# A change to a kernel

A Trainium2 kernel in raw Bass. Each change is traced through the code before it is run; then its result is given, and at the end why.

## The inputs

From the reference program:

~~~python
kernel_name = 'mk_prb_d2_jaxref_r8_1ff470'
~~~

The reference program's inputs, by name, type and shape:

~~~text
L0_attn_x: float32 [32, 256, 128]
L0_attn_Wq: float32 [128, 128]
L0_attn_bq: float32 [128]
L0_attn_Wk: float32 [128, 128]
L0_attn_bk: float32 [128]
L0_attn_Wv: float32 [128, 128]
L0_attn_bv: float32 [128]
L0_attn_Wo: float32 [128, 128]
L0_attn_bo: float32 [128]
L0_attn_g: float32 [16]
L0_attn_Wg1: float32 [64, 128]
L0_attn_bg1: float32 [64]
L0_attn_Wg2: float32 [16, 64]
L0_attn_bg2: float32 [16]
L0_ffn_Wr1: float32 [128, 32]
L0_ffn_br1: float32 [32]
L0_ffn_Wr2: float32 [32, 8]
L0_ffn_br2: float32 [8]
L0_ffn_Ws1: float32 [128, 512]
L0_ffn_bs1: float32 [512]
L0_ffn_Ws2: float32 [512, 128]
L0_ffn_bs2: float32 [128]
L0_ffn_We1: float32 [8, 128, 512]
L0_ffn_be1: float32 [8, 512]
L0_ffn_We2: float32 [8, 512, 128]
L0_ffn_be2: float32 [8, 128]
L1_attn_A_re: float32 [128, 64]
L1_attn_A_im: float32 [128, 64]
L1_attn_log_dt: float32 [128]
L1_attn_C_re: float32 [128, 64]
L1_attn_C_im: float32 [128, 64]
L1_attn_D: float32 [128]
L1_attn_W_out: float32 [128, 256]
L1_attn_b_out: float32 [256]
L1_attn_gamma: float32 [128]
L1_attn_beta: float32 [128]
L1_ffn_attn_nw: float32 [128]
L1_ffn_attn_nb: float32 [128]
L1_ffn_wg: float32 [128, 8]
L1_ffn_inter_w: float32 [8, 128, 512]
L1_ffn_inter_b: float32 [8, 512]
L1_ffn_output_w: float32 [8, 512, 128]
L1_ffn_output_b: float32 [8, 128]
L1_ffn_res_inter_w: float32 [128, 512]
L1_ffn_res_inter_b: float32 [512]
L1_ffn_res_output_w: float32 [512, 128]
L1_ffn_res_output_b: float32 [128]
L1_ffn_res_coef: float32 [128, 2]
~~~

## The kernel

This version passes the check below. Parts that the changes do not touch are left out, as marked.

~~~python
from contextlib import ExitStack, contextmanager
import numpy as np
import concourse.bass as bass
from concourse import mybir
F32 = mybir.dt.float32
F16 = mybir.dt.float16
ALU = mybir.AluOpType
ACT = mybir.ActivationFunctionType
AX = mybir.AxisListType
P = 128
B, T, D = 32, 256, 128
TOKENS = B * T
TILES = TOKENS // P
H, DK = 16, 8
HG = 64
E = 8
EA = E + 1
INTER = 512
KI = INTER // P
# ... lines 20 to 22 left out
GROUP = 4
GROUPS = TILES // GROUP
GN = GROUP * P
# ... lines 26 to 28 left out
LOW = 16
CH = 8
LEAD = 3
KPAD = P + T
WCOLS = E + 2
LOT = 256
# ... lines 35 to 40 stand in the diff
P_OUT = P_BIAS + KI
PACK = P_OUT + D
ROW_ID, ROW_DW, ROW_W2, ROW_E1 = D, D + 1, D + 2, D + 3
ROW = D + 4
# ... lines 45 to 49 left out
C_ID, C_TRI, C_JREV, C_LAG, C_MASK = 0, 128, 256, 264, 296
# ... lines 51 to 56 left out
R_END = R_BO + D
class Chain:
    def __init__(self, engine, sem, first=0):
        self.engine, self.sem, self.first, self.n = engine, sem, first, 0
# ... lines 61 to 65 left out
    def link(self, instruction):
        self.did(instruction)
        self.settle()
@contextmanager
def stage(nc, prefix, names):
    sems = {n: nc.alloc_semaphore(prefix + n) for n in names}
    with nc.Block() as block:
        yield sems, block
    nc.clear_and_free_semaphores(list(sems.values()))
    nc.all_engine_barrier()
def wait_from(engine, sem, value):
    if isinstance(value, int) and value <= 0:
        return
    engine.wait_ge(sem, value)
def staggered(engine, steps, count=GROUPS, buffers=2):
# ... lines 81 to 93 left out
def build(nc, a, out):
    with ExitStack() as ctx:
        def sb(name, shape, dt=F32):
            return ctx.enter_context(nc.sbuf_tensor(name, shape, dt))
        ps = ctx.enter_context(nc.psum_tensor("ps", [P, 8, 512], F32))
        stream = sb("stream", [P, TILES, D])
        xT = sb("xT", [P, TOKENS])
        cst = sb("cst", [P, C_END])
        rows = sb("rows", [P, R_END])
# ... lines 103 to 109 left out
        slots = sb("slots", [P, 2, TILES], mybir.dt.int32)
        table = sb("table", [P, LOTS[0]])
        table_int = sb("table_int", [P, LOTS[0]], mybir.dt.int32)
        slot_dram = [nc.dram_tensor(f"slots{i}", [(LOTS[i] * LOT + i * TOKENS), ROW], F32).ap() for i in range(2)]
        y_dram = [nc.dram_tensor(f"y{i}", [3 * TOKENS + LOTS[i] * LOT, D], F32).ap() for i in range(2)]
        kernel_dram = nc.dram_tensor("conv_kernel", [P, KPAD], F32).ap()
        ident = cst[:, C_ID:C_ID + P]
        m = dict(ps=ps, stream=stream, xT=xT, cst=cst, rows=rows, ident=ident, ident16=ident16,
                 weights=weights, power=power, post=post, kernel_dram=kernel_dram, rowbuf=rowbuf,
                 slots=slots, table=table, table_int=table_int, slot_dram=slot_dram, y_dram=y_dram,
                 xn=rowbuf[:, :, 0:D], ratio=ratio, pack0=pack0)
        m["blank"] = sb("blank", [P, BLANK, ROW])
        m["zero"] = sb("zero", [P, P])
        for name in ("cleared", "blanked", "kernel_stored", "toeplitz0", "toeplitz1", "toeplitz2"):
            m[name] = ctx.enter_context(nc.semaphore(name))
        m["packs_loaded"] = ctx.enter_context(nc.semaphore("packs_loaded"))
# ... lines 126 to 132 stand in the diff
        attention(nc, a, m)
        grouped(nc, a, m, 0)
# ... lines 135 to 144 stand in the diff
    C1 = 6.28125
    C2 = float(np.float32(np.round((TWO_PI - C1) * 2 ** 20) / 2 ** 20))
    C3 = float(np.float32(TWO_PI - C1 - C2))
    L2 = 2 * LOW
    QUADS = L2 // 4
# ... lines 150 to 153 left out
    with ExitStack() as ctx:
        def sb(name, shape, dt=F32):
            return ctx.enter_context(nc.sbuf_tensor(name, shape, dt))
# ... lines 157 to 170 left out
        bias = sb("b_router", [HG + R1, 1])
# ... lines 172 to 175 left out
        zero, blank, xn = m["zero"], m["blank"], m["xn"]
        sem, block = ctx.enter_context(stage(nc, "k_",
            ("s4_loaded", "cst_loaded", "rows_loaded", "w_loaded", "dt", "args", "expo", "sine", "pair", "pick",
                "dcol", "turned_pair", "copied", "product", "product_out", "zeroed", "cleaned", "blank", "chain",
                "ones", "power", "moments", "rstd", "xn_ready", "turned", "xT_ready", "hidden_ready", "relu_ready",
                "gelu_done", "logits") + tuple(f"x{i}" for i in range(LOADS))))
        are, aim, cre, cim = (s4[:, NS * i:NS * (i + 1)] for i in range(4))
        log_dt, skip = s4[:, 4 * NS:4 * NS + 1], s4[:, 4 * NS + 1:4 * NS + 2]
        per_load = TILES // LOADS
        tiles = lambda g: slice(g * GROUP, g * GROUP + GROUP)
        columns = lambda g: slice(g * GN, g * GN + GN)
        def store_kernel(sp):
            sp.wait_ge(sem["product_out"], ROUNDS)
            for h in range(8):
                own = slice(LOW * h, LOW * h + LOW)
                sp.dma_start(m["kernel_dram"][h::8, 0:T].rearrange("g (i j) -> i g j", j=LOW),
                                 product[own, :, own]).then_inc(m["kernel_stored"], 16)
        @block.sync
        def _(sp):
            sp.dma_start(s4[:, :], a["s4"]).then_inc(sem["s4_loaded"], 16)
            for i in range(LOADS):
                some = slice(i * per_load, (i + 1) * per_load)
                sp.dma_start(stream[:, some, :], a["x"].rearrange("(t p) d -> p t d", p=P)[:, some, :])\
                  .then_inc(sem[f"x{i}"], 16)
            sp.wait_ge(sem["blank"], 1)
            rows = BLANK * P
            for i, k in BLANK_CHUNKS:
                if (i, k) == (1, 0):
# ... lines 204 to 211 stand in the diff
        def _(pool):
            pool.memset(m["power"][:, :], -0.5).then_inc(sem["power"], 1)
            pool.memset(blank[:, :, :], 0.0).then_inc(sem["cleaned"], 1)
            pool.wait_ge(sem["cleaned"], 1)
            pool.memset(blank[:, :, ROW_E1:ROW], -1.0)
            pool.iota(blank[:, :, ROW_ID], pattern=[[1, BLANK]], base=2 * TOKENS, channel_multiplier=BLANK,
                      allow_small_or_imprecise_dtypes=True).then_inc(sem["blank"], 1)
            pool.memset(pick[:, :, :, :], 0.0).then_inc(sem["pick"], 1)
            pool.memset(zero[:, :], 0.0).then_inc(sem["zeroed"], 1)
            pool.wait_ge(sem["zeroed"], 1)
# ... lines 222 to 233 left out
        def _(act):
# ... lines 235 to 238 left out
            act.dma_start(m["rows"][:, :], a["rows"]).then_inc(sem["rows_loaded"], 16)
# ... lines 240 to 260 left out
                act.wait_ge(sem["turned"], g + 1)
# ... lines 262 to 264 left out
                act.wait_ge(sem["hidden_ready"], g + 1)
# ... lines 266 to 368 left out
            def normalise(g):
                u = g % 2
                dve.wait_ge(sem["rstd"], g + 1)
                for k in range(GROUP):
                    ins = ts(xn[:, g * GROUP + k, :], stream[:, g * GROUP + k, :], mv[:, u, k, 0:1],
                             rstd[:, u, k:k + 1], ALU.subtract, ALU.mult)
                ins.then_inc(sem["xn_ready"], 1)
# ... lines 376 to 420 left out
                ins.then_inc(sem["turned"], 1)
# ... lines 422 to 427 left out
                  .then_inc(sem["hidden_ready"], 1)
# ... lines 429 to 469 left out
    ps, cst = m["ps"], m["cst"]
    logits = ps[:, 4, :].rearrange("p (t e) -> p t e", e=E)
    with ExitStack() as ctx:
        def sb(name, shape, dt=F32):
            return ctx.enter_context(nc.sbuf_tensor(name, shape, dt))
# ... lines 475 to 482 left out
        before = sb("before2", [P, E, TILES])
        lots = sb("lots", [P, 4, E])
        reached = sb("reached", [P, LOTS[0], E])
        sem, block = ctx.enter_context(stage(nc, "t_",
            ("loaded", "args", "expo", "gate", "gated", "mask", "counts", "chain")))
        jrev = cst[:, C_JREV:C_JREV + E].unsqueeze(1).broadcast_to([P, TILES, E])
        @block.sync
        def _(sp):
            sp.dma_start(wg2[:, :], a["wg2"]).then_inc(sem["loaded"], 16)
            sp.dma_start(gb[:, :], a["gate_bias"]).then_inc(sem["loaded"], 16)
        @block.tensor
        def _(pe):
            pe.wait_ge(sem["loaded"], 32)
            pe.matmul(ps[:, 0, 0:B], wg2[:, :], m["hsum"][:, :], start=True, stop=True).then_inc(sem["gate"], 1)
            count(pe, m, sem, chosen, ones, (1, 2))
        @block.scalar
        def _(act):
            act.wait_ge(sem["loaded"], 32)
            act.wait_ge(sem["gate"], 1)
            act.activation(m["gate"][:, :], ps[:, 0, 0:B], ACT.Sigmoid, bias=gb[:, 0:1], scale=1.0 / T)
            act.activation(gs[:, :], gb[:, 1:2], ACT.Sigmoid).then_inc(sem["gated"], 1)
            act.wait_ge(sem["args"], 1)
            act.activation(z[:, :, :], z[:, :, :], ACT.Exp).then_inc(sem["expo"], 1)
            act.wait_ge(sem["args"], 2)
            act.activation(v[2][:, :], v[2][:, :], ACT.Exp, scale=0.5).then_inc(sem["expo"], 1)
# ... lines 508 to 542 left out
                c.link(dve.tensor_copy(m["slots"][:, choice, :], v[4][:, :]))
# ... lines 544 to 549 left out
def attention(nc, a, m):
    ps, stream, xT, ident, ident16 = m["ps"], m["stream"], m["xT"], m["ident"], m["ident16"]
    QUADS = H // 4
    OUT0, IN, PV, OUT1 = 4, 5, 6, 7
    with ExitStack() as ctx:
        def sb(name, shape, dt=F32):
            return ctx.enter_context(nc.sbuf_tensor(name, shape, dt))
# ... lines 557 to 567 left out
        on = sb("on", [P, 2, D])
        onT = sb("onT", [P, T])
        sem, block = ctx.enter_context(stage(nc, "a_",
            ("loaded", "v_zero", "v_ready", "qk_projected", "qk_ready", "v_projected", "v_taken", "squared", "summed",
                "norms", "normal", "highs", "stacked", "q_turned", "k_turned", "q_taken", "k_taken", "scores",
                "probs", "pv", "oT_ready", "out_turned", "rsum", "on_ready", "on_turned", "onT_ready", "mixed", "added",
                "scattered")))
# ... lines 575 to 579 left out
        def _(sp):
            sp.dma_start(wqkv[:, :], a["wqkv"]).then_inc(sem["loaded"], 16)
            sp.dma_start(wo[:, :], a["wo"]).then_inc(sem["loaded"], 16)
            sp.dma_start(m["packs"][:, :, :], a["experts0"][:, 0:E, :]).then_inc(m["packs_loaded"], 16)
            sp.dma_start(m["pack0"][:, :], a["experts0"][:, E, :]).then_inc(m["pack0_loaded"], 16)
# ... lines 585 to 653 left out
                    pe.wait_ge(sem["added"], b)
# ... lines 655 to 703 left out
            pe.wait_ge(sem["loaded"], 32)
# ... lines 705 to 707 left out
        def _(act):
            def exponent(b, p):
# ... lines 710 to 712 left out
                act.activation(probs[:, p % 4, :, :, :].rearrange("p j k t -> p j (k t)"),
                               ps[:, 2 * (p % 2):2 * (p % 2) + 2, :], ACT.Exp,
                               scale=DK ** -0.5).then_inc(sem["probs"], 1)
# ... lines 716 to 728 left out
        @block.gpsimd
        def _(pool):
# ... lines 731 to 737 stand in the diff
                    scatter(b, n)
            pool.wait_ge(sem["scattered"], 16 * 2 * TILES)
        @block.vector
        def _(dve):
            rows = m["rows"]
            def take_out(b, half):
                dve.wait_ge(sem["pv"], b * QUADS + 2 * half + 2)
                if b:
                    dve.wait_ge(sem["out_turned"], b)
                dve.tensor_copy(oT[:, 2 * half:2 * half + 2, :], ps[:, PV, :].rearrange(
                    "p (g t) -> p g t", t=T)).then_inc(sem["oT_ready"], 1)
# ... lines 749 to 767 left out
                                  AX.X, ALU.add).then_inc(sem["summed"], 1)
            def roots(b):
                dve.wait_ge(sem["summed"], b + 1)
# ... lines 771 to 813 left out
            def gate(b):
                dve.wait_ge(sem["on_turned"], b + 1)
                dve.tensor_scalar(onT[:, :], ps[:, OUT0, 0:T], m["gate"][:, b:b + 1], None, ALU.mult)\
                   .then_inc(sem["onT_ready"], 1)
            def add(b):
                dve.wait_ge(sem["mixed"], b + 1)
                s = stream[:, 2 * b:2 * b + 2, :]
                dve.tensor_tensor(s, s, ps[:, OUT1, 0:T].rearrange("p (t d) -> p t d", d=D), ALU.add)\
                   .then_inc(sem["added"], 1)
# ... lines 823 to 857 left out
    pe.matmul(m["ps"][:, banks[1], :], ones[:, :], flat, start=True, stop=True).then_inc(sem["counts"], 1)
# ... lines 859 to 861 left out
        ins = dve.tensor_tensor_scan(before[:, e, :], ones[:, 0:TILES], totals[:, e, :], 0.0, ALU.mult, ALU.add)
# ... lines 863 to 868 left out
    where = m["slots"][:, choice, tile:tile + 1]
    return pool.indirect_dma_start(m["slot_dram"][layer], bass.IndirectOffsetOnAxis(ap=where, axis=0),
                                   m["rowbuf"][:, tile, :], None)
def grouped(nc, a, m, layer):
    ps, ident = m["ps"], m["ident"]
    lots = LOTS[layer]
    act_func = (ACT.Silu, ACT.Gelu_apprx_tanh)[layer]
    HALVES = LOT // P
    with ExitStack() as ctx:
        def sb(name, shape, dt=F32):
            return ctx.enter_context(nc.sbuf_tensor(f"{name}_{layer}", shape, dt))
        packs = m["packs"]
        own = sb("own", [P, UNROLL, PACK])
        nwb = sb("nwb_g", [P, 2])
        rows = sb("slot_rows", [P, UNROLL, HALVES, ROW])
        xs = sb("slot_x", [P, 2, LOT])
        hidden = sb("slot_h", [P, 2, KI, LOT])
        first = sb("first", [P, UNROLL, HALVES])
        weight = sb("weight", [P, UNROLL, HALVES])
        where = sb("where", [P, UNROLL, HALVES], mybir.dt.int32)
        y = sb("slot_y", [P, UNROLL, HALVES, D])
        sem, block = ctx.enter_context(stage(nc, f"r{layer}_",
            ["loaded", "own_ready", "turned", "x_ready", "upped", "hidden_ready", "downed",
                "first_ready", "picked", "weight_ready", "biased", "y_ready", "y_seen", "y_free"]
               + [f"rows{j}" for j in range(UNROLL)] + [f"sent{j}" for j in range(UNROLL)]))
        slots = m["slot_dram"][layer][0:lots * LOT, :].rearrange("(t p j) d -> p t (j d)", p=P, j=HALVES)
        @block.sync
        def _(sp):
            sp.dma_start(nwb[:, :], a["nwb"]).then_inc(sem["loaded"], 16)
            with sp.Fori(0, lots // UNROLL) as i:
                for j in range(UNROLL):
                    sp.wait_ge(sem["downed"], i * UNROLL + j + 1)
                    sp.wait_ge(sem["weight_ready"], i * UNROLL + j + 1)
                    sp.dma_start(rows[:, j, :, :].rearrange("p h d -> p (h d)"),
                                 slots[:, bass.ds(i * UNROLL + j, 1), :].rearrange("p t d -> p (t d)"))\
                      .then_inc(sem[f"rows{j}"], 16)
# ... lines 905 to 909 left out
                dve.wait_ge(sem["downed"], t + 1)
# ... lines 911 to 926 left out
                dve.wait_ge(sem["turned"], t + 1)
                dve.wait_ge(sem["upped"], (t + 1) * 2)
# ... lines 929 to 933 left out
                ins.then_inc(sem["x_ready"], 1)
            def put_y(t, j):
                dve.wait_ge(sem["weight_ready"], t + UNROLL + 1)
                dve.wait_ge(sem["downed"], t + UNROLL + 1)
                dve.tensor_tensor(y[:, j, :, :], ps[:, 6 + j % 2, 0:HALVES * D].rearrange("p (h d) -> p h d", d=D),
                                  own[:, j, P_OUT:PACK].unsqueeze(1).broadcast_to([P, HALVES, D]),
                                  ALU.add).then_inc(sem["biased"], 1)
                dve.wait_ge(sem["biased"], t + 1)
                for h in range(HALVES):
                    ins = dve.tensor_scalar(y[:, j, h, :], y[:, j, h, :], weight[:, j, h:h + 1], None, ALU.mult)
                ins.then_inc(sem["y_ready"], 1)
            dve.sem_inc(sem["x_ready"], 2)
            dve.sem_inc(sem["y_ready"], 2)
            dve.sem_inc(sem["weight_ready"], UNROLL)
            dve.wait_ge(sem["loaded"], 16)
# ... lines 949 to 954 left out
                pool.wait_ge(sem["y_ready"], t + 3)
# ... lines 956 to 967 left out
            pe.sem_inc(sem["downed"], UNROLL)
            pe.sem_inc(sem["upped"], 4)
            def turn(t, j):
                pe.wait_ge(sem[f"rows{j}"], rows_loaded(t, j))
                pe.wait_ge(sem["x_ready"], t + 1)
                for h in range(HALVES):
                    ins = pe.transpose(ps[:, 4 + j % 2, P * h:P * h + P], rows[:, j, h, 0:D], ident)
                ins.then_inc(sem["turned"], 1)
            def make_hidden(t, j):
                pe.wait_ge(sem["x_ready"], t + 3)
                pe.wait_ge(sem["own_ready"], t + 1)
                pe.wait_ge(sem["hidden_ready"], t + 1)
# ... lines 980 to 983 left out
                        ins.then_inc(sem["upped"], 1)
            def make_out(t, j):
                pe.wait_ge(sem["hidden_ready"], t + 3)
                pe.wait_ge(sem["y_ready"], t + 1)
                for h in range(HALVES):
                    for k in range(KI):
                        n = INTER + D * k
                        ins = pe.matmul(ps[:, 6 + j % 2, P * h:P * h + P], hidden[:, j % 2, k, P * h:P * h + P],
                                        own[:, j, n:n + D], start=(k == 0), stop=(k == KI - 1))
                ins.then_inc(sem["downed"], 1)
# ... lines 994 to 1007 left out
def shared0_and_gate1(nc, a, m):
    ps, stream, xT, ident, z = m["ps"], m["stream"], m["xT"], m["ident"], m["xn"]
    pack = m["pack0"]
    BUFFERS = 2
    EARLY = 12
    with ExitStack() as ctx:
        def sb(name, shape, dt=F32):
            return ctx.enter_context(nc.sbuf_tensor(name, shape, dt))
# ... lines 1016 to 1032 left out
        def _(sp):
            sp.dma_start(wg[:, :], a["wg"]).then_inc(sem["loaded"], 16)
            sp.dma_start(nwb[:, :], a["nwb"]).then_inc(sem["loaded"], 16)
            for g in range(GROUPS):
                if g >= BUFFERS:
                    sp.wait_ge(sem["consumed"], g - BUFFERS + 1)
                for c in range(2):
                    sp.dma_start(routed[:, g % BUFFERS, c, :, :], y[c][:, tiles(g), :])\
                      .then_inc(sem[f"routed{g % BUFFERS}"], 16)
            for q in range(LEAD):
                load_toeplitz(sp, m, q)
# ... lines 1044 to 1068 left out
            def make_out(g):
                pe.wait_ge(sem["hidden_ready"], (g + 1) * KI)
                if g:
                    pe.wait_ge(sem["summed"], g)
                for t in range(GROUP):
                    for k in range(KI):
                        n = P_DOWN + D * k
                        ins = pe.matmul(ps[:, 4, P * t:P * t + P], hidden[:, g % 2, k, P * t:P * t + P],
                                        pack[:, n:n + D], start=(k == 0), stop=(k == KI - 1))
                ins.then_inc(sem["downed"], 1)
# ... lines 1079 to 1140 left out
        def _(dve):
            c = Chain(dve, sem["chain"])
            tt, ts = dve.tensor_tensor, dve.tensor_scalar
            def add_routed(g):
                r = routed[:, g % BUFFERS]
                dve.wait_ge(sem[f"routed{g % BUFFERS}"], 32 * (g // BUFFERS + 1))
                c.link(tt(r[:, 0], r[:, 0], r[:, 1], ALU.add))
                tt(stream[:, tiles(g), :], stream[:, tiles(g), :], r[:, 0], ALU.add).then_inc(sem["consumed"], 1)
# ... lines 1149 to 1164 left out
            def add_and_measure(g):
# ... lines 1166 to 1179 left out
                raised, own = spread[:, u, 0, :], spread[:, u, 1, :]
# ... lines 1181 to 1183 left out
                ts(own, own, EPS_NW, None, ALU.add).then_inc(sem["raised"], 1)
# ... lines 1185 to 1188 left out
            add_routed(0)
            for g in range(GROUPS):
                add_and_measure(g)
                if g + 1 < GROUPS:
                    add_routed(g + 1)
# ... lines 1194 to 1227 stand in the diff
    for k in range(GROUP):
        ins = dve.bn_stats(stats[:, k, :], tile_of(source, first + k))
# ... lines 1230 to 1249 left out
    pool.wait_ge(sem["raised"], g + 1)
    pool.tensor_tensor(rstd, rstd, power[:, 0:GROUP], ALU.pow).then_inc(sem["rstd"], 1)
# ... lines 1252 to 1258 stand in the diff
    CHUNKS, QUADS = D // CH, CH // 4
    SHARED_OUT = 3
# ... lines 1261 to 1266 stand in the diff
        hidden = sb("h1", [P, 2, KI, GN])
        result = sb("result1", [P, GROUP, D])
# ... lines 1269 to 1277 stand in the diff
        n = 3 * GROUP * 2 * D
        z = late[:, n:n + 3 * GN].rearrange("p (u k d) -> p u k d", u=3, d=D)
        yT = late[:, n + 3 * GN:n + 5 * GN].rearrange("p (u n) -> p u n", u=2)
        early = lambda i, e: m["y"][:, 512 * i:512 * i + 64 * e].rearrange("p (t e) -> p t e", e=e)
        gates, mask, place, slot = (early(i, E) for i in range(4))
        before = m["y"][:, 2048:2560].rearrange("p (e t) -> p e t", e=E)
        coef = early(5, 2)
# ... lines 1285 to 1292 stand in the diff
                "normal", "scaled", "added", "scattered")))
        tiles = lambda g: slice(g * GROUP, g * GROUP + GROUP)
        @block.sync
# ... lines 1296 to 1306 stand in the diff
                if q >= 2:
                    pool.wait_ge(sem["convolved"], q - 1)
                for t in range(2):
                    ins = pool.tensor_tensor(
                        xc[:, q % 2, :, t, :], z0[:, t::2, q * CH:q * CH + CH].rearrange("p b c -> p c b"),
                        m["ratio"][:, t::2].unsqueeze(1).broadcast_to([P, CH, B]), ALU.mult)
                ins.then_inc(sem["xc_ready"], 1)
            def scatter(first, n):
                pool.wait_ge(sem["slots"], 1)
                for t in range(first, first + n):
                    scatter_tile(pool, m, 1, t, 0).then_inc(sem["scattered"], 16)
# ... lines 1318 to 1322 left out
            def add(g):
                pool.wait_ge(sem["scaled"], g + 1)
                pool.wait_ge(sem["evicted"], g + 1)
                some = stream[:, tiles(g), :]
                pool.tensor_tensor(some, some, z[:, g % 3, :, :], ALU.add).then_inc(sem["added"], 1)
# ... lines 1328 to 1333 left out
            done = 24
            for g in range(GROUPS + 3):
# ... lines 1336 to 1339 left out
                if done < TILES:
                    scatter(done, 3)
                    done += 3
                    if done + 3 > TILES:
# ... lines 1344 to 1349 stand in the diff
                pe.wait_ge(m[f"toeplitz{q % LEAD}"], 16 * (q // LEAD + 1))
                pe.wait_ge(sem["xc_ready"], q + 1)
                if q >= 2:
                    pe.wait_ge(sem["yb_ready"], q - 1)
# ... lines 1354 to 1363 left out
                ins.then_inc(sem["convolved"], 1)
            def turn(q):
                pe.wait_ge(sem["yb_ready"], q + 1)
                if q < 2:
                    pe.wait_ge(sem["slots"], 1)
                else:
                    pe.wait_ge(sem["placed"], q - 1)
                for t in range(2):
                    for k in range(QUADS):
                        first = (t * QUADS + k) * P
                        ins = pe.transpose(ps[:, TURNED[q % 2], first:first + P], yb[:, q % 2, k, P * t:P * t + P],
# ... lines 1375 to 1389 stand in the diff
                for t in range(GROUP):
# ... lines 1391 to 1405 stand in the diff
                if g == 0:
                    pe.wait_ge(sem["placed"], CHUNKS)
# ... lines 1408 to 1412 left out
            def project(g):
                pe.wait_ge(sem["yT_ready"], g + 1)
                if g:
                    pe.wait_ge(sem["biased"], g)
# ... lines 1417 to 1434 left out
            done = 11
            for g in range(GROUPS):
                turn_y(g)
                half(done)
                done += 1
                project(g)
# ... lines 1441 to 1447 stand in the diff
            def take_chunk(q):
                act.wait_ge(sem["convolved"], q + 1)
                if q >= 2:
                    act.wait_ge(sem["turned"], q - 1)
# ... lines 1452 to 1468 stand in the diff
                if g >= 2:
                    act.wait_ge(sem["projected"], g - 1)
                else:
                    act.wait_ge(sem["convolved"], CHUNKS)
                act.activation(yT[:, g % 2, :], ps[:, GLU_TURN[g % 2], :], ACT.Gelu_apprx_tanh)\
                   .then_inc(sem["yT_ready"], 1)
            def gate(g):
                act.wait_ge(sem["biased"], g + 1)
                act.activation(glu[:, g % 3, :, D:2 * D], glu[:, g % 3, :, D:2 * D], ACT.Tanh, scale=0.5)\
                   .then_inc(sem["tanh"], 1)
            def normalise(g):
                u = g % 3
                act.wait_ge(sem["offset"], g + 1)
                if g >= 3:
                    act.wait_ge(sem["added"], g - 2)
                for k in range(GROUP):
                    ins = act.activation(z[:, u, k, :], glu[:, u, k, 0:D], ACT.Identity,
                                         bias=offset[:, u, k:k + 1], scale=rstd[:, u, k:k + 1])
                ins.then_inc(sem["normal"], 1)
            act.wait_ge(sem["args"], 1)
# ... lines 1489 to 1495 stand in the diff
            take_chunk(1)
            for q in range(2, CHUNKS):
                take_chunk(q)
                if q % 2:
# ... lines 1500 to 1523 stand in the diff
            tt, ts, stt = dve.tensor_tensor, dve.tensor_scalar, dve.scalar_tensor_tensor
            wide = lambda t: t.unsqueeze(2).broadcast_to([P, TILES, E])
            def choose():
                jrev = cst[:, C_JREV:C_JREV + E].unsqueeze(1).broadcast_to([P, TILES, E])
# ... lines 1528 to 1555 left out
            def put_chunk(q):
                dve.wait_ge(sem["turned"], q + 1)
# ... lines 1558 to 1561 left out
                ins.then_inc(sem["placed"], 1)
            def evict(g):
                dve.wait_ge(sem["downed"], g + 1)
                if g:
                    dve.wait_ge(sem["evicted"], g)
                tt(result[:, :, :], ps[:, SHARED_OUT, :].rearrange("p (k d) -> p k d", d=D),
                   pack[:, P_OUT:PACK].unsqueeze(1).broadcast_to([P, GROUP, D]), ALU.add).then_inc(sem["summed"], 1)
                dve.wait_ge(sem["summed"], g + 1)
                for k in range(GROUP):
                    t = g * GROUP + k
                    ins = stt(stream[:, t, :], result[:, k, :], weights[:, t, E:E + 1], stream[:, t, :],
# ... lines 1573 to 1582 stand in the diff
                    dve.wait_ge(sem["normal"], g - 2)
                tt(glu[:, g % 3, :, :], ps[:, GLU[0]:GLU[0] + 2, :].rearrange("p k (j d) -> p (k j) d", d=2 * D),
                   rows[:, R_BOUT:R_BOUT + 2 * D].unsqueeze(1).broadcast_to([P, GROUP, 2 * D]), ALU.add)\
                    .then_inc(sem["biased"], 1)
            def gate_and_measure(g):
# ... lines 1588 to 1590 left out
                stt(value, glu[:, u, :, D:2 * D], 1.0, value, ALU.add, ALU.mult).then_inc(sem["gated"], 1)
# ... lines 1592 to 1599 left out
                ts(rstd[:, u, :], mv[:, u, :, 1], 4 * EPS, None, ALU.add).then_inc(sem["raised"], 1)
            def make_offset(g):
                u = g % 3
                dve.wait_ge(sem["rstd"], g + 1)
                c.link(tt(offset[:, u, :], mv[:, u, :, 0], rstd[:, u, :], ALU.mult))
                tt(offset[:, u, :], zeros[:, :], offset[:, u, :], ALU.subtract).then_inc(sem["offset"], 1)
            def scale(g):
                dve.wait_ge(sem["normal"], g + 1)
                tt(z[:, g % 3, :, :], z[:, g % 3, :, :],
                   rows[:, R_GAMMA:R_GAMMA + D].unsqueeze(1).broadcast_to([P, GROUP, D]), ALU.mult)\
# ... lines 1610 to 1616 stand in the diff
                if q % 2:
                    half(3 + q // 2 - 1)
            put_chunk(CHUNKS - 2)
# ... lines 1620 to 1645 stand in the diff
    c[:, C_TRI:C_TRI + P] = np.triu(np.ones((P, P)), 1)
    c[:, C_JREV:C_JREV + E] = E - np.arange(E)
    down = np.arange(LOW)[::-1]
    c[:, C_LAG:C_LAG + 2 * LOW] = np.concatenate([down, LOW * down])
    c[:, C_COUNT:C_COUNT + LOTS[0]] = np.arange(LOTS[0])
# ... lines 1651 to 1654 left out
def arrange(i):
# ... lines 1656 to 1659 left out
    def pack(up, shared_up, down, shared_down, bias, shared_bias, out, shared_out):
# ... lines 1661 to 1688 left out
    return {k: np.ascontiguousarray(v) for k, v in r.items()}
def kernel(**inputs):
    import concourse.bacc as bacc
    from concourse.bass_utils import run_bass_kernel_spmd
# ... lines 1693 to 1699 stand in the diff
~~~

## The check

Each version is built for the chip and then run in the instruction-level simulator with its race detector on. The run must end, and the outputs must be finite and agree with the reference within bounds. A version can fail by a data race, a semaphore race, a deadlock, NaN or inf, wrong values, a read of memory that it has not written, or a refusal by the build. The simulator fills memory that was never written with NaN and refuses most reads of bytes that still belong to an earlier tile.

## Change 1, to the kernel above

~~~diff
--- before.py
+++ after.py
@@ -35,6 +35,7 @@
 LOTS = (2 * TOKENS // LOT + E, TOKENS // LOT)
 UNROLL = 4
 BLANK = 8
+SPARE = 3
 BLANK_CHUNKS = [(i, k) for i in range(2) for k in range(LOTS[i] * LOT // (BLANK * P))]
 P_DOWN = INTER
 P_BIAS = P_DOWN + KI * D
@@ -126,7 +127,7 @@
         m["pack0_loaded"] = ctx.enter_context(nc.semaphore("pack0_loaded"))
         m["hsum"] = sb("hsum", [HG, B])
         m["gate"] = sb("gate", [P, B])
-        head(nc, a, m)
+        head(nc, a, m, out)
         m["packs"] = sb("packs", [P, E, PACK])
         m["y"] = m["packs"][:, :, :].rearrange("p e n -> p (e n)")[:, 0:TILES * D]
         top2(nc, a, m)
@@ -135,10 +136,8 @@
         with ExitStack() as layer:
             m["toeplitz"] = layer.enter_context(nc.sbuf_tensor("toeplitz", [P, LEAD, CH, T], F32))
             shared0_and_gate1(nc, a, m)
-            middle(nc, a, m)
-        grouped(nc, a, m, 1)
-        add_routed(nc, m, out.rearrange("(t p) d -> p t d", p=P))
-def head(nc, a, m):
+            middle(nc, a, m, out)
+def head(nc, a, m, out):
     ps, cst, stream, xT, ident = m["ps"], m["cst"], m["stream"], m["xT"], m["ident"]
     MAGIC = 1.5 * 2.0 ** 23
     TWO_PI = 2 * np.pi
@@ -204,8 +203,9 @@
                     store_kernel(sp)
                 sp.dma_start(m["slot_dram"][i][rows * k:rows * (k + 1), :].rearrange("(p j) d -> p j d", p=P),
                              blank[:, :, :]).then_inc(m["blanked"], 16)
-            for k in range(TOKENS // rows):
-                sp.dma_start(m["y_dram"][1][rows * k:rows * (k + 1), :].rearrange("(p j) d -> p j d", p=P),
+            for k in range(SPARE):
+                first = TOKENS + k * rows
+                sp.dma_start(out[first:first + rows, :].rearrange("(p j) d -> p j d", p=P),
                              blank[:, :, 0:D]).then_inc(m["cleared"], 16)
             sp.wait_ge(m["kernel_stored"], 16 * (1 + 8))
         @block.gpsimd
@@ -731,7 +731,7 @@
             def scatter(b, n):
                 pool.wait_ge(sem["probs"], b * PAIRS + 2 * n + 1)
                 scatter_tile(pool, m, 0, 2 * b + n // 2, n % 2).then_inc(sem["scattered"], 16)
-            pool.wait_ge(m["cleared"], 16 * (TOKENS // (BLANK * P)))
+            pool.wait_ge(m["cleared"], 16 * SPARE)
             pool.wait_ge(m["blanked"], 16 * len(BLANK_CHUNKS))
             for b in range(B):
                 for n in range(4):
@@ -1194,34 +1194,6 @@
                 normalise(g)
             take_logits(7, 0, EARLY)
             take_logits(5, EARLY, GROUPS)
-def add_routed(nc, m, out):
-    stream = m["stream"]
-    buffers = 4
-    with ExitStack() as ctx:
-        routed = ctx.enter_context(nc.sbuf_tensor("routed1", [P, buffers, GROUP, D], F32))
-        sem, block = ctx.enter_context(stage(nc, "z_", ["added", "stored"] + [f"routed{u}" for u in range(buffers)]))
-        y = m["y_dram"][1][0:TOKENS, :].rearrange("(t p) d -> p t d", p=P)
-        @block.sync
-        def _(sp):
-            def load(g, u):
-                wait_from(sp, sem["added"], g - buffers + 1)
-                sp.dma_start(routed[:, u, :, :], y[:, bass.ds(g * GROUP, GROUP), :]).then_inc(sem[f"routed{u}"], 16)
-            staggered(sp, [(load, 0)], GROUPS, buffers)
-        @block.vector
-        def _(dve):
-            def add(g, u):
-                dve.wait_ge(sem[f"routed{u}"], g * (16 // buffers) + (16 - 16 // buffers * u))
-                tiles = stream[:, bass.ds(g * GROUP, GROUP), :]
-                dve.tensor_tensor(tiles, tiles, routed[:, u, :, :], ALU.add).then_inc(sem["added"], 1)
-            staggered(dve, [(add, 0)], GROUPS, buffers)
-        @block.scalar
-        def _(act):
-            def store(g, u):
-                act.wait_ge(sem["added"], g + 1)
-                tiles = bass.ds(g * GROUP, GROUP)
-                act.dma_start(out[:, tiles, :], stream[:, tiles, :]).then_inc(sem["stored"], 16)
-            staggered(act, [(store, 0)], GROUPS, buffers)
-            act.wait_ge(sem["stored"], 16 * GROUPS)
 def tile_of(t, k):
     return t[:, bass.ds(k, 1), :].rearrange("p k d -> p (k d)")
 def moments(dve, sem, g, source, first, stats, mv, rstd, post, eps):
@@ -1252,7 +1224,7 @@
 def load_toeplitz(sp, m, q):
     src = bass.AP(m["kernel_dram"].tensor, q * (CH * KPAD), [[1, P], [KPAD, CH], [1, T]])
     sp.dma_start(m["toeplitz"][:, q % LEAD, :, :], src).then_inc(m[f"toeplitz{q % LEAD}"], 16)
-def middle(nc, a, m):
+def middle(nc, a, m, out):
     ps, stream, xT, ident, rows, cst = m["ps"], m["stream"], m["xT"], m["ident"], m["rows"], m["cst"]
     weights, z0, toeplitz, pack = m["weights"], m["xn"], m["toeplitz"], m["pack0"]
     y = m["y"].rearrange("p (t h) -> p t h", h=D)
@@ -1261,6 +1233,10 @@
     CONV, TURNED = (4, 5), (6, 7)
     GLU_TURN, GLU = (4, 7), (5, 6)
     COUNTS = (6, 7)
+    ROW_TURN = (4, 5)
+    ROW_BUFFERS, SENDS = 3, 4
+    ALL = 2 * GROUPS
+    PER = GROUPS // E
     with ExitStack() as ctx:
         def sb(name, shape, dt=F32):
             return ctx.enter_context(nc.sbuf_tensor(name, shape, dt))
@@ -1269,9 +1245,10 @@
         xc = sb("xc", [P, 2, CH, 2, B])
         yb = sb("yb", [P, 2, QUADS, T])
         w_out = sb("w_out", [P, 2 * D])
+        nwb = sb("nwb1", [P, 2])
         stats, mv = sb("stats2", [P, GROUP, 6]), sb("mv2", [P, 3, GROUP, 2])
         rstd, offset = sb("rstd2", [P, 3, GROUP]), sb("offset2", [P, 3, GROUP])
-        zeros = sb("zeros4", [P, GROUP])
+        zeros, place1 = sb("zeros4", [P, GROUP]), sb("place1", [P, GROUP])
         token = cst[:, C_TOKEN:C_TOKEN + TILES]
         late = toeplitz[:, :, :, :].rearrange("p b c t -> p (b c t)")
         glu = late[:, 0:3 * GROUP * 2 * D].rearrange("p (u k d) -> p u k d", u=3, d=2 * D)
@@ -1285,8 +1262,17 @@
         ones = m["y"][:, 3072:3072 + P]
         v = [m["y"][:, 3584 + 64 * i:3584 + 64 * i + 64] for i in range(4)]
         total = m["y"][:, 4096:4096 + E]
+        rows1 = xT[:, 0:ROW_BUFFERS * GROUP * ROW].rearrange("p (u k d) -> p u k d", u=ROW_BUFFERS, d=ROW)
+        n = ROW_BUFFERS * GROUP * ROW
+        xs = xT[:, n:n + 2 * GN].rearrange("p (u n) -> p u n", u=2)
+        n += 2 * GN
+        routed = xT[:, n:n + SENDS * GN].rearrange("p (u k d) -> p u k d", u=SENDS, d=D)
+        where = sb("where1", [P, SENDS, GROUP], mybir.dt.int32)
+        slots = m["slot_dram"][1][0:TOKENS, :].rearrange("(g p k) d -> g p (k d)", p=P, k=GROUP)
+        final = out[0:TOKENS, :].rearrange("(t p) d -> p t d", p=P)
         sem, block = ctx.enter_context(stage(nc, "m_",
-            ("loaded", "xc_ready", "convolved", "yb_ready", "turned", "placed",
+            tuple(f"rows{j}" for j in range(ROW_BUFFERS)) + tuple(f"sent{j}" for j in range(SENDS)) +
+            ("stored", "rows_turned", "x_ready", "y_biased", "y_ready", "loaded", "xc_ready", "convolved", "yb_ready", "turned", "placed",
                 "upped", "hidden_ready", "downed", "summed", "evicted",
                 "args", "expo", "mask", "counts", "chain", "slots", "zeros",
                 "y_turned", "yT_ready", "projected", "biased", "tanh", "gated", "stats", "raised", "rstd", "offset",
@@ -1296,11 +1282,32 @@
         def _(sp):
             sp.dma_start(pack[:, :], a["experts1"][:, E, :]).then_inc(sem["loaded"], 16)
             sp.dma_start(w_out[:, :], a["w_out"]).then_inc(sem["loaded"], 16)
+            sp.dma_start(nwb[:, :], a["nwb"]).then_inc(sem["loaded"], 16)
             for q in range(LEAD, CHUNKS):
                 sp.wait_ge(sem["convolved"], q - LEAD + 1)
                 load_toeplitz(sp, m, q)
+            def store(g):
+                sp.wait_ge(sem["added"], g + 1)
+                sp.dma_start(final[:, tiles(g), :], stream[:, tiles(g), :]).then_inc(sem["stored"], 16)
+            def load_rows(r):
+                if r >= ROW_BUFFERS:
+                    sp.wait_ge(sem["y_ready"], r - ROW_BUFFERS + 1)
+                sp.dma_start(rows1[:, r % ROW_BUFFERS, :, :].rearrange("p k d -> p (k d)"), slots[r, :, :])\
+                  .then_inc(sem[f"rows{r % ROW_BUFFERS}"], 16)
+            for g in range(GROUPS - 6):
+                store(g)
             sp.wait_ge(sem["y_turned"], GROUPS)
-            sp.dma_start(m["packs"][:, :, :], a["experts1"][:, 0:E, :]).then_inc(m["packs_loaded"], 16)
+            for e in range(E):
+                sp.dma_start(m["packs"][:, e, :], a["experts1"][:, e, :]).then_inc(m["packs_loaded"], 16)
+            sp.wait_ge(sem["scattered"], 16 * TILES)
+            sp.wait_ge(sem["upped"], GROUPS // 2 * KI)
+            for r in range(ROW_BUFFERS):
+                load_rows(r)
+            for g in range(GROUPS - 6, GROUPS):
+                store(g)
+            for r in range(ROW_BUFFERS, GROUPS):
+                load_rows(r)
+            sp.wait_ge(sem["stored"], 16 * GROUPS)
         @block.gpsimd
         def _(pool):
             def take_chunk(q):
@@ -1344,6 +1351,15 @@
                         scatter(done, TILES - done)
                         done = TILES
             pool.wait_ge(sem["scattered"], 16 * TILES)
+            pool.wait_ge(sem["stored"], 16 * GROUPS)
+            for r in range(GROUPS):
+                pool.wait_ge(sem["y_ready"], r + 1)
+                for k in range(GROUP):
+                    pool.indirect_dma_start(
+                        out, bass.IndirectOffsetOnAxis(ap=where[:, r % SENDS, k:k + 1], axis=0),
+                        routed[:, r % SENDS, k, :], None, compute_op=ALU.add).then_inc(sem[f"sent{r % SENDS}"], 16)
+            for j in range(SENDS):
+                pool.wait_ge(sem[f"sent{j}"], 16 * GROUP * (GROUPS // SENDS))
         @block.tensor
         def _(pe):
             def convolve(q):
@@ -1375,15 +1391,23 @@
                                            ident)
                 ins.then_inc(sem["turned"], 1)
             def make_hidden(g):
+                r = g - GROUPS
                 if g == 0:
-                    pe.wait_ge(sem["loaded"], 32)
+                    pe.wait_ge(sem["loaded"], 48)
+                if r >= 0:
+                    pe.wait_ge(sem["x_ready"], r + 1)
+                    pe.wait_ge(m["packs_loaded"], 16 + 16 * (r // PER + 1))
+                    own, x = m["packs"][:, r // PER, :], xs[:, r % 2, :]
+                else:
+                    own, x = pack, xT[:, g * GN:g * GN + GN]
                 for k in range(KI):
                     n = g * KI + k
                     if n >= 3:
                         pe.wait_ge(sem["hidden_ready"], n - 2)
-                    pe.matmul(ps[:, n % 3, :], pack[:, P * k:P * k + P], xT[:, g * GN:g * GN + GN],
+                    pe.matmul(ps[:, n % 3, :], own[:, P * k:P * k + P], x,
                               start=True, stop=True).then_inc(sem["upped"], 1)
             def make_out(g):
+                own = m["packs"][:, (g - GROUPS) // PER, :] if g >= GROUPS else pack
                 pe.wait_ge(sem["hidden_ready"], (g + 1) * KI)
                 if g:
                     pe.wait_ge(sem["summed"], g)
@@ -1391,15 +1415,27 @@
                     for k in range(KI):
                         n = P_DOWN + D * k
                         ins = pe.matmul(ps[:, SHARED_OUT, P * t:P * t + P], hidden[:, g % 2, k, P * t:P * t + P],
-                                        pack[:, n:n + D], start=(k == 0), stop=(k == KI - 1))
+                                        own[:, n:n + D], start=(k == 0), stop=(k == KI - 1))
                 ins.then_inc(sem["downed"], 1)
+            def turn_rows(r):
+                pe.wait_ge(sem[f"rows{r % ROW_BUFFERS}"], 16 * (r // ROW_BUFFERS + 1))
+                if r < 2:
+                    pe.wait_ge(sem["biased"], GROUPS)
+                else:
+                    pe.wait_ge(sem["x_ready"], r - 1)
+                for k in range(GROUP):
+                    ins = pe.transpose(ps[:, ROW_TURN[r % 2], P * k:P * k + P],
+                                       rows1[:, r % ROW_BUFFERS, k, 0:D], ident)
+                ins.then_inc(sem["rows_turned"], 1)
             def half(i):
                 if i == 0:
                     make_hidden(0)
-                elif i == 2 * GROUPS - 1:
-                    make_out(GROUPS - 1)
+                elif i == 2 * ALL - 1:
+                    make_out(ALL - 1)
                 elif i % 2:
                     make_hidden((i + 1) // 2)
+                    if GROUPS <= (i + 1) // 2 + 1 < ALL:
+                        turn_rows((i + 1) // 2 + 1 - GROUPS)
                 else:
                     make_out(i // 2 - 1)
             def turn_y(g):
@@ -1441,7 +1477,7 @@
                 if g in (5, 11):
                     half(done)
                     done += 1
-            for i in range(done, 2 * GROUPS):
+            for i in range(done, 2 * ALL):
                 half(i)
         @block.scalar
         def _(act):
@@ -1452,17 +1488,18 @@
                 act.copy(yb[:, q % 2, :, :], ps[:, CONV[q % 2], :].rearrange("p (j t) -> p j t", t=T)[:, :, ::-1])\
                    .then_inc(sem["yb_ready"], 1)
             def activate(g):
+                own = m["packs"][:, (g - GROUPS) // PER, :] if g >= GROUPS else pack
                 if g >= 2:
                     act.wait_ge(sem["downed"], g - 1)
                 for k in range(KI):
                     n = g * KI + k
                     act.wait_ge(sem["upped"], n + 1)
                     act.activation(hidden[:, g % 2, k, :], ps[:, n % 3, :], ACT.Gelu_apprx_tanh,
-                                   bias=pack[:, P_BIAS + k:P_BIAS + k + 1]).then_inc(sem["hidden_ready"], 1)
+                                   bias=own[:, P_BIAS + k:P_BIAS + k + 1]).then_inc(sem["hidden_ready"], 1)
             def half(i):
                 if i == 0:
                     activate(0)
-                elif i % 2 and i < 2 * GROUPS - 1:
+                elif i % 2 and i < 2 * ALL - 1:
                     activate((i + 1) // 2)
             def take_yT(g):
                 act.wait_ge(sem["y_turned"], g + 1)
@@ -1489,7 +1526,7 @@
             act.activation(gates, gates, ACT.Exp).then_inc(sem["expo"], 1)
             act.wait_ge(sem["args"], 2)
             act.activation(coef, coef, ACT.Exp).then_inc(sem["expo"], 1)
-            act.wait_ge(sem["loaded"], 32)
+            act.wait_ge(sem["loaded"], 48)
             take_chunk(0)
             half(0)
             half(1)
@@ -1500,24 +1537,23 @@
                     half(3 + q // 2 - 1)
             half(10)
             done = 11
-            for g in range(GROUPS + 2):
-                if g < GROUPS:
-                    take_yT(g)
-                if 1 <= g <= GROUPS:
+            for g in range(GROUPS):
+                take_yT(g)
+                if g >= 1:
                     gate(g - 1)
-                if g < GROUPS:
-                    half(done)
-                    done += 1
+                half(done)
+                done += 1
                 if g >= 2:
                     normalise(g - 2)
                 if g in (5, 11):
                     half(done)
                     done += 1
-                if g >= GROUPS - 1:
-                    for i in range(2):
-                        if done < 2 * GROUPS:
-                            half(done)
-                            done += 1
+            half(done)
+            gate(GROUPS - 1)
+            normalise(GROUPS - 2)
+            normalise(GROUPS - 1)
+            for i in range(done + 1, 2 * ALL):
+                half(i)
         @block.vector
         def _(dve):
             c = Chain(dve, sem["chain"])
@@ -1573,10 +1609,31 @@
                               ALU.mult, ALU.add)
                 ins.then_inc(sem["evicted"], 1)
             def half(i):
-                if i == 2 * GROUPS - 1:
-                    evict(GROUPS - 1)
-                elif i and i % 2 == 0:
+                if i and i % 2 == 0:
                     evict(i // 2 - 1)
+            def take_rows(r):
+                dve.wait_ge(sem["rows_turned"], r + 1)
+                if r >= 2:
+                    dve.wait_ge(sem["upped"], (GROUPS + r - 1) * KI)
+                if r >= SENDS:
+                    dve.wait_ge(sem[f"sent{r % SENDS}"], 16 * GROUP * (r // SENDS))
+                some = rows1[:, r % ROW_BUFFERS, :, :]
+                area = float(BLANK * P * (r // 2 % SPARE))
+                c.link(stt(place1[:, :], some[:, :, ROW_W2], -area, some[:, :, ROW_ID], ALU.mult, ALU.add))
+                ts(where[:, r % SENDS, :], place1[:, :], -float(TOKENS), None, ALU.add)
+                ts(xs[:, r % 2, :], ps[:, ROW_TURN[r % 2], :], nwb[:, 0:1], nwb[:, 1:2], ALU.mult, ALU.add)\
+                    .then_inc(sem["x_ready"], 1)
+            def put_y(r):
+                dve.wait_ge(sem["downed"], GROUPS + r + 1)
+                some = routed[:, r % SENDS, :, :]
+                tt(some, ps[:, SHARED_OUT, :].rearrange("p (k d) -> p k d", d=D),
+                   m["packs"][:, r // PER, P_OUT:PACK].unsqueeze(1).broadcast_to([P, GROUP, D]), ALU.add)\
+                    .then_inc(sem["summed"], 1)
+                dve.wait_ge(sem["summed"], GROUPS + r + 1)
+                for k in range(GROUP):
+                    ins = ts(routed[:, r % SENDS, k, :], routed[:, r % SENDS, k, :],
+                             rows1[:, r % ROW_BUFFERS, k, ROW_DW:ROW_DW + 1], None, ALU.mult)
+                ins.then_inc(sem["y_ready"], 1)
             def add_bias(g):
                 dve.wait_ge(sem["projected"], g + 1)
                 if g >= 3:
@@ -1610,7 +1667,7 @@
                     .then_inc(sem["scaled"], 1)
             c.did(dve.memset(zeros[:, :], 0.0))
             choose()
-            dve.wait_ge(sem["loaded"], 32)
+            dve.wait_ge(sem["loaded"], 48)
             half(2)
             for q in range(2, CHUNKS):
                 put_chunk(q - 2)
@@ -1620,26 +1677,32 @@
             half(10)
             put_chunk(CHUNKS - 1)
             done = 11
-            for g in range(GROUPS + 3):
+            for g in range(GROUPS):
                 if g >= 3:
                     scale(g - 3)
-                if 1 <= g <= GROUPS:
+                if g >= 1:
                     gate_and_measure(g - 1)
-                if g < GROUPS:
-                    half(done)
-                    done += 1
-                if 1 <= g <= GROUPS:
+                half(done)
+                done += 1
+                if g >= 1:
                     make_offset(g - 1)
-                if g < GROUPS:
-                    add_bias(g)
+                add_bias(g)
                 if g in (5, 11):
                     half(done)
                     done += 1
-                if g >= GROUPS:
-                    for i in range(2):
-                        if done < 2 * GROUPS:
-                            half(done)
-                            done += 1
+            scale(GROUPS - 3)
+            gate_and_measure(GROUPS - 1)
+            make_offset(GROUPS - 1)
+            take_rows(0)
+            evict(GROUPS - 2)
+            scale(GROUPS - 2)
+            scale(GROUPS - 1)
+            take_rows(1)
+            evict(GROUPS - 1)
+            for r in range(GROUPS):
+                if r + 2 < GROUPS:
+                    take_rows(r + 2)
+                put_y(r)
 def constants():
     c = np.zeros((P, C_END), np.float32)
     c[:, C_ID:C_ID + P] = np.eye(P)
@@ -1693,7 +1756,7 @@
     arrays = arrange(inputs)
     nc = bacc.Bacc("TRN2", target_bir_lowering=False, num_devices=1)
     a = {k: nc.dram_tensor("in_" + k, v.shape, F32, kind="ExternalInput").ap() for k, v in arrays.items()}
-    out = nc.dram_tensor("out", (TOKENS, D), F32, kind="ExternalOutput").ap()
+    out = nc.dram_tensor("out", (TOKENS + SPARE * BLANK * P, D), F32, kind="ExternalOutput").ap()
     build(nc, a, out)
     r = run_bass_kernel_spmd(nc, [{"in_" + k: v for k, v in arrays.items()}], core_ids=[0])
-    return np.asarray(r.results[0]["out"]).reshape(B, T, D)
+    return np.asarray(r.results[0]["out"])[0:TOKENS].reshape(B, T, D)
~~~

### Trace

1. Hunks in order.
 - SPARE = 3 is added. `head`, `middle` take `out`. `grouped(…,1)` and `add_routed` go.
 - Head clears `out[TOKENS + k*1024 …]` for k = 0..2 instead of y_dram[1]. The attention pool waits `16 * SPARE`.
 - `middle` gains nwb, place1, where, and views rows1, xs, routed over xT, plus semaphores rows0-2, sent0-3, stored, rows_turned, x_ready, y_biased, y_ready.
 - sp: stores, per-expert pack loads, row loads. pool: accumulating scatter to `out`.
 - pe, act, dve: make_hidden, make_out, activate for g up to 31, turn_rows, take_rows, put_y; tails rewritten.
 - `out` grows to 8192+3072 rows; the host slices it.

2. Constants. TILES = 64, GROUPS = 16, GN = 512, ALL = 32, PER = 2, KI = 4, ROW = 132. LOTS[1] = 32, so slot area 1 has 8192 real slots, then spill rows. Slots per expert would be 1024, if top-1 gives every expert a fixed capacity of 1024. `grouped(1)` previously used LOTS = TOKENS/LOT = 32 lots without the +E that layer 0 has, so each expert owned 4 lots = 1024 slots; PER = 2 groups of 512 matches.

3. Slot contents. A blank slot holds ROW_ID = 2*TOKENS + p*8 + j (16384..17407), ROW_W2 = 0, ROW_E1 = -1, DW = 0. `place1 = W2 * -area + ID`, then minus TOKENS: blank gives 8192..9215. If W2 were 0 on blank slots, area would never be added. What W2 holds is decided by `memset(blank[:, :, ROW_E1:ROW], -1.0)`: ROW_E1 = D+3 and ROW = D+4, so only E1 is -1. Blank W2 is 0.

4. So what do real rows hold? A real row for layer 1 must give where = token. With ROW_ID = token, place = token - 8192 is negative; it must carry TOKENS in ID. The writing of rowbuf's ID, DW, W2 for layer 1 stands in left-out lines of shared0_and_gate1 or middle's `choose`. In layer 0 ids for second choice are presumably token + TOKENS, and y_dram has 3*TOKENS + LOTS[i]*LOT rows, which agrees with blank base 2*TOKENS.

5. Was the old layer 1 consistent? add_routed read `y_dram[1][0:TOKENS]` and head cleared that same range. grouped's where came from `first` (left out). In layer 0 a row serves either choice, so `first` is picked with E1 against the expert, W2 the second weight, and DW the difference: weight = W2 + first*DW, id = ID + TOKENS*(1-first) or the like. For first = 1, weight = W2+DW. For layer 1, weight = DW means W2 = 0 on real rows, and first always 1. The target could then be ID - TOKENS*first with ID = token + TOKENS: this gives token for real rows, and for a blank with E1 = -1 first = 0, id 16384+, inside y_dram's rows. That fits `-float(TOKENS)` here. The setting lines are not printed.

6. Then `W2 * -area` matters only if W2 is nonzero on blanks. Blank W2 = 0 from `memset(blank, 0.0)` restricted afterwards to E1 and ID. Does a left-out line change W2? The pool body's lines 222 to 233 are unseen, but sp stores blank after `sem["blank"]`, 1. Blank destinations therefore all fall in area 0: 8192..9215, regardless of r. `area` has no effect on them. Indices stay in bounds of 11264 rows.

7. Does that hurt? Several blank slots across groups share a destination. Blank slot s of a 1024-row chunk has ID 16384 + (s mod 1024), since the chunk rearranges "(p j)". Expert e owns exactly one 1024 chunk, so group pair (2e, 2e+1) covers each spare row once; the next expert repeats it. Area was meant to rotate by r // 2 % 3, so that repeats lie 6 groups apart. With four send slots, take_rows(r) waits `sent{r % SENDS}`, 16*4*(r//4): put_y(r) follows the send of r-4. With area rotation, a repeat at r+6 would be ordered behind r. Without it, repeat at r+2 is not ordered: `sent{r%4}` for r+2 waits only the send of r-2. Two accumulating DMAs to the same bytes of `out` would be in flight unordered, and the Trainium skill says of accumulating DMAs that another write landing between the read and the write is lost and that the earlier semaphore must be waited on. The added value is y*DW = 0 on blanks, so values survive, but the race detector sees unordered accesses.

8. Could W2 be -1 on blanks? `ROW_ID, ROW_DW, ROW_W2, ROW_E1 = D, D + 1, D + 2, D + 3`; the slice starts at D+3. No. For real rows, would W2 be nonzero? rowbuf keeps layer 0's W2 unless rewritten; if W2 held -1 or a weight for real rows, the destination would be wrong at r//2%3 != 0. Neither reading makes W2 a blank flag. The diff's sign, `-area` times W2, calls for W2 = -1 on blanks, and E1 holds exactly -1 there.

9. Are blanks scattered at all? Experts with capacity 1024 and 8192 tokens: unless every expert gets exactly 1024, some of each expert's slots remain blank, or overflow goes to rows past 8192 (slot_dram has `LOTS*LOT + i*TOKENS`). Blanks exist in at least two experts on ordinary inputs. A repeat needs equal (s mod 1024) in two adjacent experts: slots are filled from the low end, so trailing blanks coincide at the high end, e.g. slot 1023 in experts e and e+1, groups 2e+1 and 2e+3.

10. Is there another order between sends r and r+2? Pool waits only `y_ready`, r+3. y_ready(r+2) follows take_rows(r+2), whose sent wait is for r-2; load_rows reuse waits y_ready; make_out needs summed. None waits sent of r. All on one pool queue, but the skill says two DMAs through the same engine are not ordered. Whether the detector orders DMAs of one software queue is unstated; the author's SPARE with four send buffers suggests that it does not.

11. Real rows: each token goes to one slot, so destinations are unique, and `pool.wait_ge(sem["stored"], 256)` closes them against the plain stores of the base. The spare rows' zeroing is closed by `cleared` at 48 in attention.

12. Space: xT holds 8192 floats; 3*4*132 = 1584, + 1024 + 2048 = 4656 fits. Overlap with xT's last readers: row loads wait upped >= 8*4 = 32, so groups 0..7 (columns 0..4095) are read; loads touch 0..1583. xs begins at 1584..2607; routed 2608..4655 reaches group 9, and take_rows/put_y come after `evict(GROUPS - 2)`, which is past those matmuls. take_rows(0) writes xs after group 7. Closed.

13. PSUM: ROW_TURN 4, 5 are GLU_TURN[0] and GLU[0]; turn_rows(0), (1) wait `biased` 16. turn_rows(r>=2) waits x_ready r-1. Bank 4's yT read precedes projected 16, thus biased 16. Closed.

14. Deadlock around the tail: pe i = 29 runs make_hidden(15), then turn_rows(0); i = 31 runs make_hidden(16), needing x_ready 1, then turn_rows(1). pe make_out(14) at i = 30 needs summed 14. dve: take_rows(0), evict(14), take_rows(1), evict(15), take_rows(2) needs upped (16+1)*4, which make_hidden(16) gives before turn_rows(2). In order.

15. packs: 16 from layer 0, plus 16 per expert; the wait `16 + 16*(e+1)` can be met by a later expert's partial increments, since DMAs sharing one semaphore finish in any order. For e = 0, value 32 is reachable with expert 1's early increments while expert 0's last engine is pending. `sp` issues all eight back to back with no waits. The skill warns of exactly this count: one semaphore per in-flight slot. `routed` and `rows` use split semaphores for that reason, while here one semaphore serves eight in-flight packs with intermediate waits. Likewise `stored`, `scattered`, `loaded` are only waited at full totals.

16. Ranking. The pack wait is met first in time: make_hidden(16) can pass on mixed increments and read expert 0's pack while its DMA writes, a wait that different increments can meet. The spare-row repeat comes later, at send r+2. The first is structural on every input and is reported as a semaphore race if the detector tracks increment sources; the second would show as a data race. The forecast is a failure, most likely a semaphore race on `packs_loaded`.

Verdict before the run: it fails with a semaphore race (chance of passing: 22 in 100).

### Result

The version failed with a data race.

~~~text
RaceCondition: Single-core race (core 0)
READ(out) without proper synchronization with prior op WRITE(out) that updates m_sent1 to 208, but this READ only waited on m_sent1 >= 192 since its last clear or decrement (183 increments before that are not counted). Both are SDMA packets (numbered per (queue, engine) ring, over the whole run, in the order their producers registered them): prior is packet #388 on SWDGE queue 0 (qPoolDynamic) engine 2; current is packet #396 on SWDGE queue 0 (qPoolDynamic) engine 2: same ring (engine 2), but no packet from #388 up to (not including) #396 carries DMB, and a bit on the later packet itself order [cut]
Prior Instruction I-11627 :  PL DMACopy out=[dt.float32@out_set:[[128, 11264], [1, 128]]] in=[dt.float32@xT_set+3120:[[8192, 128], [1, 128]], dt.int32@where1_set+4:[[16, 128], [1, 1]], R[Pool_last_index_11625]] queue=qPoolDynamic mode=Copy oob_is_err=True cce_op=AluOpType.add single_packet=False ant_dge_precooked=False  update:S[m_sent1]+=16
Current Instruction I-11653 :  PL DMACopy out=[dt.float32@out_set:[[128, 11264], [1, 128]]] in=[dt.float32@xT_set+4144:[[8192, 128], [1, 128]], dt.int32@where1_set+12:[[16, 128], [1, 1]], R[Pool_last_index_11651]] queue=qPoolDynamic mode=Copy oob_is_err=True cce_op=AluOpType.add single_packet=False ant_dge_precooked=False  update:S[m_sent3]+=16
~~~

## Trying a fix

Step 7 found it, with step 6. `m_sent1` at 208 is group 13, tile 0 (192 + 16); `where1_set+12` on `m_sent3` is group 15, tile 0. ROW_W2 is 0 on blanks, so areas 0 and 1 coincide; ROW_ID can flag blanks. The message is cut after "order".

~~~diff
--- before.py
+++ after.py
@@ -1620,6 +1620,6 @@
                 some = rows1[:, r % ROW_BUFFERS, :, :]
                 area = float(BLANK * P * (r // 2 % SPARE))
-                c.link(stt(place1[:, :], some[:, :, ROW_W2], -area, some[:, :, ROW_ID], ALU.mult, ALU.add))
-                ts(where[:, r % SENDS, :], place1[:, :], -float(TOKENS), None, ALU.add)
+                c.link(ts(place1[:, :], some[:, :, ROW_ID], float(2 * TOKENS), area, ALU.is_ge, ALU.mult))
+                stt(where[:, r % SENDS, :], some[:, :, ROW_ID], -float(TOKENS), place1[:, :], ALU.add, ALU.add)
                 ts(xs[:, r % 2, :], ps[:, ROW_TURN[r % 2], :], nwb[:, 0:1], nwb[:, 1:2], ALU.mult, ALU.add)\
                     .then_inc(sem["x_ready"], 1)
~~~

Blanks have ROW_ID from 16384 up, so they now take areas 0, 1024 and 2048; real rows, likely below 16384, stay at ROW_ID - TOKENS. A repeat is then six groups away, and take_rows(r + 4) has already waited for the send of r. The largest index, 11263, fits. No tile or count is added. The shared `packs_loaded` count remains a risk, though the run passed its last wait, as do the unprinted ROW_ID values. Chance of passing: 80 in 100.

The patched version passed the check.

The pass confirms that the rotation over three areas now acts and that the check finds no further fault. The patched version was not run on a chip. This is a cure: blanks are told by `ROW_ID`, nothing waits longer, and no part of the change is given up. That real rows stay below 16384 rests on left-out lines. The `packs_loaded` count, called a risk before the run, is not one here: every read of these packs stands behind the wait for `rows0`, as shown at the end.

## Why change 1 failed

The rule is in the Trainium skill's DMA page: an accumulating DMA reads its destination and writes it later, so a second access to the same bytes must wait for the first one's semaphore. Within one ring a later read is not ordered after an earlier write, so the shared Pool queue is no substitute.

Before the change, layer 1 sent to `y_dram[1]` in lots of 256 slots with UNROLL = 4 buffers. A blank's `ROW_ID` recurs every 1024 slots, which is four lots, so a repeated destination would have met the same buffer; how the old code set blank destinations, and its `sent{j}` wait, are not printed.

Groups of 512 slots put the repeat two groups apart. `dve` runs `take_rows(r + 4)` before `put_y(r + 2)`, and its `sent{r % SENDS}` wait covers the send of r, so the earlier repeats are ordered. `if r + 2 < GROUPS` skips that call for r = 12 and 13: groups 14 and 15 are sent with no wait for groups 12 and 13. The reported pair, 13 and 15, is one of these two.

On a chip the loss would be harmless: `put_y` multiplies by DW, 0 on blanks, and the host keeps `[0:TOKENS]`. Only the checker objects (not run on a chip).

The trace in hindsight. Steps 3 and 8 hold, and steps 7 and 10 found the kind of race reported. But step 7's "repeat at r+2 is not ordered" and step 10's "None waits sent of r" are false for r up to 11: both overlooked that `take_rows(r + 4)` stands before `put_y(r + 2)`. They are true only for the last two pairs. Step 16 went wrong: it ranked the `packs_loaded` wait first and called the failure a semaphore race "structural on every input", although its own condition was "if the detector tracks increment sources".

Step 10 cited the DMA page rightly, that such DMAs are not ordered, and left open only whether the detector follows it, leaning the right way. The printed mismatch, an `area` term that can never act on a blank beside a -1 written only to E1, was the stronger evidence: a defeated protection.

Steps 15 and 16 also missed what orders the pack reads. `make_hidden(16)` first waits for `x_ready`, which follows `turn_rows(0)` and its wait for `rows0` at 16. `sp` issues that row load behind the eight packs on the same queue, and 128 partitions put each of these DMAs on all 16 engines. By the DMA page an engine's semaphore increment lands only after every earlier write of that engine, so all eight packs have landed by then. The count `16 + 16 * (r // PER + 1)` alone would not show it.

Step 9's filling from the low end is likely; the lines that assign slots are not printed. Its blanks "in at least two experts" is not shown either: uneven counts guarantee one such expert, and the race needs blanks in both experts 6 and 7. Step 12 misplaced `take_rows`: `take_rows(0)` stands before `evict(GROUPS - 2)`. Its conclusion holds, because `routed` is written only by `put_y`, and `take_rows(0)` writes `xs` after `turn_rows(0)`, which follows `make_hidden(15)`.

To carry over. When padding rows are spread over spare destinations by a multiplied field, check the value that initialises that field, and compare the repeat distance of destinations with the distance covered by the send waits, also at the end of the loop, where the waits of later rounds are missing. For unordered accumulating DMAs, rank such a repeat as a data race even where the values added are zero.
